# A change to a kernel

A Trainium2 kernel in Tile for eight cores. Each change is traced through the code before it is run; then its result is given, and at the end why.

## The inputs

From the reference program:

~~~python
kernel_name = 'mk_vit_tower_cls_d1_tok_img256_r4_722f26'
~~~

The reference program's inputs, by name, type and shape, before any split over the cores:

~~~text
x: bfloat16 [4, 64, 128, 64]
cls_tok: bfloat16 [1, 1, 64]
L0_tok_W: bfloat16 [64, 1152]
L0_attn_Wq: bfloat16 [64, 64]
L0_attn_bq: bfloat16 [64]
L0_attn_Wk: bfloat16 [64, 64]
L0_attn_bk: bfloat16 [64]
L0_attn_Wv: bfloat16 [64, 64]
L0_attn_bv: bfloat16 [64]
L0_attn_beta: bfloat16 [2]
L0_ffn_Wg: bfloat16 [64, 8]
L0_ffn_bg: bfloat16 [8]
L0_ffn_W1: bfloat16 [8, 64, 256]
L0_ffn_b1: bfloat16 [8, 256]
L0_ffn_W2: bfloat16 [8, 256, 64]
L0_ffn_b2: bfloat16 [8, 64]
~~~

## The kernel

This version passes the check below.

~~~python
import math
import ml_dtypes
import numpy as np
import concourse.bass as bass
import concourse.tile as tile
from concourse import mybir
BF = mybir.dt.bfloat16
F32 = mybir.dt.float32
ALU = mybir.AluOpType
ACT = mybir.ActivationFunctionType
AX = mybir.AxisListType
EPS = 1e-5
SCALES = (24.0, 720.0)
C_ID, C_AVG, C_CEN, C_I2, C_BSEL, C_END = 0, 128, 256, 320, 384, 512
LOGIT_BOUND = 60.0
def input_shard_spec():
    return {"x": (("core_a", "core_b"), None, None, None)}
def _bf(a):
    return np.ascontiguousarray(a.astype(ml_dtypes.bfloat16))
def _dft():
    c = np.zeros((36, 32))
    t = np.arange(16)
    rows = [np.cos(2 * np.pi * f * t / 16) / 4 for f in range(9)]
    rows += [-np.sin(2 * np.pi * f * t / 16) / 4 * (0 < f < 8) for f in range(9)]
    for q in range(2):
        for f in range(18):
            for jh in range(2):
                for h in range(2):
                    for j in range(4):
                        c[q * 18 + f, q * 16 + jh * 8 + j * 2 + h] = rows[f][8 * h + 4 * jh + j]
    return _bf(c)
def _consts():
    c = np.zeros((128, C_END))
    c[:, C_ID:C_ID + 128] = np.eye(128)
    c[:, C_AVG:C_AVG + 128] = np.kron(np.eye(2), np.ones((64, 64)) / 64.0)
    cen = np.eye(64) - np.ones((64, 64)) / 64.0
    c[:, C_CEN:C_CEN + 64] = np.concatenate([cen, cen], 0)
    c[:, C_I2:C_I2 + 64] = np.concatenate([np.eye(64), np.eye(64)], 0)
    for p in (65, 66):
        c[0, C_BSEL + p] = 1
    for p in (67, 68):
        c[1, C_BSEL + p] = 1
    return _bf(c)
def _trig(pos, first):
    pos = np.asarray(pos, np.float64)
    r = [np.full(pos.shape, first)]
    for T in SCALES:
        r += [np.cos(2 * np.pi * pos / T), np.sin(2 * np.pi * pos / T)]
    return np.stack(r)
def _tables():
    col = np.arange(512)
    nh, k, v = col // 256, (col // 64) % 4, col % 64
    out = []
    for half in range(2):
        own = 1 + v * 16 + half * 8 + nh * 4 + k
        oth = 1 + v * 16 + (1 - half) * 8 + nh * 4 + k
        out.append(np.concatenate([_trig(np.concatenate([own, [0], oth]), 1.0),
                                   _trig(np.concatenate([own, [0]]), 0.0)], 1))
    return _bf(np.stack(out))
def _sel():
    s = np.zeros((2, 128, 2), np.float32)
    s[0, :, 0] = 1.0
    s[1, :, 1] = 1.0
    return s
def kernel(tc: tile.TileContext, ins: dict, outs: list) -> None:
    nc = tc.nc
    out = outs[0]
    x = ins["x"]
    pe, dve, act, pool, sp = nc.tensor, nc.vector, nc.scalar, nc.gpsimd, nc.sync
    fdr = nc.inline_tensor(_dft(), name="dftc")
    cdr = nc.inline_tensor(_consts(), name="cst")
    tdr = nc.inline_tensor(_tables(), name="trig")
    sdr = nc.inline_tensor(_sel(), name="stab")
    with (
        tc.sbuf_pool(name="sb", bufs=1) as sb,
        tc.sbuf_pool(name="wk", bufs=2) as wk,
        tc.psum_pool(name="pb", bufs=2) as pb,
        tc.psum_pool(name="ps", bufs=3) as ps,
        tc.psum_pool(name="pa", bufs=1) as pa,
        tc.manual_schedule(),
    ):
        def big():
            return pb.tile([128, 1024], F32, tag="big", name="big")
        def small():
            return ps.tile([128, 512], F32, tag="small", name="small")
        def acc():
            return pa.tile([128, 512], F32, tag="acc", name="acc")
        row = lambda d: d.rearrange("(o p) -> o p", o=1)
        col = lambda d: d.rearrange("(p o) -> p o", o=1)
        act.preload_act_table_set("natural_log_exp_and_others")
        wf = sb.tile([36, 32, 64], BF, name="wf")
        dft = sb.tile([36, 32], BF, name="dft")
        cst = sb.tile([128, C_END], BF, name="cst")
        wq = sb.tile([64, 64], BF, name="wq")
        wkt = sb.tile([64, 64], BF, name="wkt")
        for q in range(2):
            act.dma_start(out=wf[q * 18:q * 18 + 18],
                          in_=ins["L0_tok_W"][q * 32:q * 32 + 32, :].rearrange("i (f c) -> f i c", c=64))
        half_s = sp.partition_id() % 2
        beta = sb.tile([2, 1], BF, name="beta")
        xt = [sb.tile([128, 8, 4, 64], BF, name=f"xt{g}") for g in range(2)]
        xh = x[0].rearrange("c (hf m jh j) v -> hf jh c m (j v)", hf=2, jh=2, j=4)
        own_src = xh[bass.ds(half_s, 1)].rearrange("a jh c m f -> (a jh) c m f")
        oth_src = xh[bass.ds(1 - half_s, 1)].rearrange("a jh c m f -> (a jh) c m f")
        def xload(g, src):
            for jh in range(2):
                sp.dma_start(out=xt[g][jh * 64:jh * 64 + 64].rearrange("p m j v -> p m (j v)"), in_=src[jh])
        w1 = sb.tile([128, 8, 256], BF, name="w1")
        w2 = sb.tile([128, 8, 2, 64], BF, name="w2")
        xn2t = sb.tile([128, 514], BF, name="xn2t")
        qt = sb.tile([128, 514], BF, name="qt")
        kt = sb.tile([128, 1026], BF, name="kt")
        warm = sb.tile([128, 512], BF, name="warm")
        dve.memset(warm[:], 0.0)
        dve.memset(kt[64:128, :], 0.0)
        dve.memset(w1[64:128].rearrange("p e h -> p (e h)"), 0.0)
        dve.memset(qt[64:128, :], 0.0)
        dve.memset(xn2t[64:128, :], 0.0)
        xload(0, own_src)
        half_row = lambda t, c0, c1: t[bass.ds(half_s, 1), :, c0:c1].rearrange("a r c -> (a r) c")
        sel = sb.tile([128, 2], F32, name="sel")
        tq = sb.tile([69, 513], BF, name="tq")
        sp.dma_start(out=sel[:], in_=half_row(sdr, 0, 2))
        sp.dma_start(out=cst[:], in_=cdr[:, :])
        xload(1, oth_src)
        sp.dma_start(out=tq[64:69, :], in_=half_row(tdr, 1025, 1538))
        sp.dma_start(out=kt[64:69, 0:1025], in_=half_row(tdr, 0, 1025))
        sp.dma_start(out=w1[0:64], in_=ins["L0_ffn_W1"][:, :, :].rearrange("e d h -> d e h"))
        sp.dma_start(out=w1[64:65].rearrange("p e h -> p (e h)"),
                     in_=ins["L0_ffn_b1"][:, :].rearrange("(o e) h -> o (e h)", o=1))
        sp.dma_start(out=w2[:].rearrange("p e c d -> p e (c d)"),
                     in_=ins["L0_ffn_W2"][:, :, :].rearrange("e (p c) d -> p e (c d)", c=2))
        padt = sb.tile([64, 64], BF, name="padt")
        blk8 = sb.tile([64, 8, 64], BF, name="blk8")
        et = [sb.tile([128, 4, 64], BF, name=f"et{g}") for g in range(2)]
        etp = [sb.tile([128, 64], BF, name=f"etp{g}") for g in range(2)]
        ut = [[sb.tile([128, 257], BF, name=f"ut{g}{nh}") for nh in range(2)] for g in range(2)]
        wvv = sb.tile([64, 64], BF, name="wvv")
        bq = sb.tile([64, 1], BF, name="bq")
        wva = sb.tile([69, 65], BF, name="wva")
        clsb = sb.tile([1, 64], BF, name="clsb")
        wg = sb.tile([65, 8], BF, name="wg")
        b2 = sb.tile([8, 64], BF, name="b2")
        pool.dma_start(out=dft[:], in_=fdr[:, :])
        pool.dma_start(out=beta[:], in_=col(ins["L0_attn_beta"][:]))
        pool.dma_start(out=wq[:], in_=ins["L0_attn_Wq"][:, :])
        pool.dma_start(out=wkt[:], in_=ins["L0_attn_Wk"][:, :])
        pool.dma_start(out=padt[:], in_=x[0, :, 127, :])
        pool.dma_start(out=blk8[:].rearrange("p j v -> p (j v)"), in_=x[0, :, 64:72, :].rearrange("c j v -> c (j v)"))
        pool.dma_start(out=bq[:], in_=col(ins["L0_attn_bq"][:]))
        pool.dma_start(out=ut[0][1][0:64, 256:257], in_=col(ins["cls_tok"][0, 0]))
        pool.dma_start(out=wvv[:], in_=ins["L0_attn_Wv"][:, :])
        halfrow = sb.tile([1, 128], BF, name="halfrow")
        eps = sb.tile([128, 1], F32, name="eps")
        mhalf = sb.tile([128, 4], F32, name="mhalf")
        auw = sb.tile([64, 66], BF, name="auw")
        onec = sb.tile([64, 1], F32, name="onec")
        dve.memset(eps[:], EPS)
        dve.memset(halfrow[:], 0.5)
        dve.memset(onec[:], 1.0)
        dve.memset(mhalf[:], -0.5)
        dve.memset(auw[:], 0.0)
        dve.memset(ut[0][0][:, 256:257], 0.0)
        dve.memset(ut[0][1][64:128, 256:257], 0.0)
        dve.memset(wva[:], 0.0)
        dve.memset(wva[64:65, 64:65], 1.0)
        pool.dma_start(out=wva[64:65, 0:64], in_=row(ins["L0_attn_bv"][:]))
        pool.dma_start(out=clsb[:], in_=ins["cls_tok"][0])
        pool.dma_start(out=wg[0:64], in_=ins["L0_ffn_Wg"][:, :])
        pool.dma_start(out=wg[64:65], in_=row(ins["L0_ffn_bg"][:]))
        pool.dma_start(out=b2[:], in_=ins["L0_ffn_b2"][:, :])
        ops = [acc()]
        def fill(n, cols=512, dst=None):
            for _ in range(n):
                pe.matmul((ops[0] if dst is None else dst)[:, 0:cols], lhsT=warm[:, 0:128], rhs=warm[:, 0:cols], start=True, stop=True,
                          skip_group_check=True)
        fill(6)
        wps = [small(), small()]
        weff = sb.tile([128, 4, 128], BF, name="weff")
        wdst = weff[:].rearrange("p j (h q i i2) -> p i2 (j h) q i", h=2, q=2, i2=2)
        for b in range(2):
            for i in range(8):
                ii = 2 * (8 * b + i)
                pe.matmul(wps[b][:, i * 32:i * 32 + 32], lhsT=wf[:, ii:ii + 2, :].rearrange("p a c -> p (a c)"),
                          rhs=dft[:], start=True, stop=True)
        fill(3)
        for b in range(2):
            wsrc = wps[b][:, 0:256].rearrange("p (i q jh t) -> p jh t q i", i=8, q=2, jh=2)
            for i2 in range(2):
                for jh in range(2):
                    d = wdst[jh * 64:jh * 64 + 64, i2, :, :, 8 * b:8 * b + 8]
                    s_ = wsrc[i2 * 64:i2 * 64 + 64, jh]
                    if b:
                        act.copy(d, s_)
                    else:
                        dve.tensor_copy(d, s_)
        sa = auw[:, 0:64]
        uq = sb.tile([128, 2], F32, name="uq")
        ausq = sb.tile([64, 66], F32, name="ausq")
        aus = sb.tile([64, 1], F32, name="aus")
        flag = sb.tile([1, 1], mybir.dt.int32, name="flag")
        dve.tensor_scalar(auw[0:2, 65:66], beta[:], math.sqrt(2.0) / 64.0, None, ALU.mult)
        def conv(g, u, part):
            for j in range(4):
                s = dict(start=(j == 0), stop=(j == 3))
                if part == 0:
                    pe.matmul(u[0][:, 0:320], lhsT=weff[:, j, :], rhs=xt[g][:, 0:5, j, :], **s)
                elif part == 1:
                    pe.matmul(u[1][:, 0:256], lhsT=weff[:, j, :], rhs=xt[g][:, 4:8, j, :], **s)
                else:
                    pe.matmul(u[1][:, 256:320], lhsT=weff[:, j, :], rhs=et[g][:, j, :], start=(j == 0), stop=False)
                    pe.matmul(u[1][:, 256:320], lhsT=weff[:, j, :], rhs=etp[g][:], start=False, stop=(j == 3))
        def tok_copy(g, u, nh, r):
            p = slice(r * 64, r * 64 + 64)
            (act.copy if nh == 0 or (g and r == 0) else dve.tensor_copy)(ut[g][nh][p, 0:256], u[nh][p, r * 64:r * 64 + 256])
        def edge(g):
            for jh in range(2):
                p = slice(jh * 64, jh * 64 + 64)
                dve.tensor_scalar(etp[g][p, :], padt[:], sel[0:64, 1 - g:2 - g], None, ALU.mult)
                dve.tensor_scalar(et[g][p].rearrange("p j v -> p (j v)"),
                                  blk8[:, jh * 4:jh * 4 + 4, :].rearrange("p j v -> p (j v)"), sel[0:64, g:g + 1], None,
                                  ALU.mult)
        W = (257, 256)
        sq = [sb.tile([128, W[g]], BF, name=f"sq{g}") for g in range(2)]
        rstd = [sb.tile([128, W[g]], F32, name=f"rstd{g}") for g in range(2)]
        K0 = (0, 513)
        def center(g, hc):
            for r in range(2):
                pe.matmul(hc[r * 64:r * 64 + 64, 0:W[g]], lhsT=cst[:, C_CEN:C_CEN + 64],
                          rhs=ut[g][r][:, 0:W[g]], start=True, stop=True)
        def square(g, hc):
            act.activation(sq[g][:], hc[:, 0:W[g]], ACT.Square)
        def rms(g, var):
            pe.matmul(var[:, 0:W[g]], lhsT=cst[:, C_AVG:C_AVG + 128], rhs=sq[g][:], start=True, stop=True)
            act.activation(rstd[g][:], var[:, 0:W[g]], ACT.Ln, bias=eps[:])
            act.activation(rstd[g][:], rstd[g][:], ACT.Exp, scale=-0.5)
        def scale(g, hc):
            dve.tensor_tensor(kt[0:64, K0[g]:K0[g] + 256], hc[0:64, 0:256], rstd[g][0:64, 0:256], ALU.mult)
            dve.tensor_tensor(kt[0:64, K0[g] + 256:K0[g] + 256 + W[g]], hc[64:128, 0:W[g]], rstd[g][64:128, :], ALU.mult)
        edge(0)
        u0 = [big(), big()]
        conv(0, u0, 0)
        conv(0, u0, 1)
        aps = small()
        pe.matmul(aps[0:64, 0:64], lhsT=wq[:], rhs=wkt[:], start=True, stop=True)
        pe.matmul(aps[0:64, 64:65], lhsT=wkt[:], rhs=bq[:], start=True, stop=True)
        conv(0, u0, 2)
        for r in range(2):
            tok_copy(0, u0, 0, r)
        dve.tensor_scalar(sa, aps[0:64, 0:64], 0.125, None, ALU.mult)
        dve.tensor_scalar(auw[:, 64:65], aps[0:64, 64:65], 1.0 / 64.0, None, ALU.mult)
        for r in range(2):
            tok_copy(0, u0, 1, r)
        act.activation(ausq[:], auw[:], ACT.Square, accum_out=aus[:])
        hc0 = small()
        center(0, hc0)
        pe.matmul(aps[0:1, 66:67], lhsT=aus[:], rhs=onec[:], start=True, stop=True)
        pe.matmul(aps[:, 65:66], lhsT=cst[0:2, C_BSEL:C_BSEL + 128], rhs=beta[:], start=True, stop=True)
        square(0, hc0)
        dve.tensor_scalar(flag[:], aps[0:1, 66:67], LOGIT_BOUND ** 2 / (3.0 * 64.0 ** 2), None, ALU.is_le)
        safe = nc.values_load(flag[0:1, 0:1], engines=[mybir.EngineType.PE, mybir.EngineType.Activation,
                                                       mybir.EngineType.DVE])
        dve.tensor_scalar(uq[0:64, 0:1], aps[0:64, 64:65], 0.125, None, ALU.mult)
        dve.tensor_copy(uq[64:69, 1:2], aps[64:69, 65:66])
        edge(1)
        var0 = small()
        rms(0, var0)
        u1 = [big(), big()]
        for part in range(3):
            conv(1, u1, part)
        wvp = ps.tile([64, 64], BF, tag="small", name="wvp")
        pe.transpose(wvp[:], wvv[:], cst[0:64, C_ID:C_ID + 64])
        dve.tensor_scalar(qt[64:69, 0:513], tq[64:69, :], uq[64:69, 1:2], None, ALU.mult)
        fill(1)
        tok_copy(1, u1, 0, 0)
        tok_copy(1, u1, 0, 1)
        tok_copy(1, u1, 1, 0)
        scale(0, hc0)
        tok_copy(1, u1, 1, 1)
        g0, g1 = small(), small()
        pe.matmul(g0[0:64, 0:256], lhsT=sa, rhs=kt[0:64, 0:256], start=True, stop=True)
        pe.matmul(g1[0:64, 0:257], lhsT=sa, rhs=kt[0:64, 256:513], start=True, stop=True)
        act.activation(qt[0:64, 0:256], g0[0:64, 0:256], ACT.Identity, bias=uq[0:64, 0:1])
        dve.tensor_copy(wva[0:64, 0:64], wvp[:])
        dve.tensor_scalar(qt[0:64, 256:513], g1[0:64, 0:257], uq[0:64, 0:1], None, ALU.add)
        hc1 = small()
        center(1, hc1)
        square(1, hc1)
        fill(1)
        def maxima():
            var = small()
            rms(1, var)
            scale(1, hc1)
            neg = sb.tile([128, 128], BF, name="neg")
            dve.tensor_scalar(neg[:], cst[:, C_ID:C_ID + 128], -1.0, None, ALU.mult)
            mxr = sb.tile([128, 4], F32, name="mxr")
            mxb = sb.tile([128, 4], BF, name="mxb")
            lastp = small()
            for k in range(4):
                s = big()
                qs = slice(k * 128, k * 128 + 128)
                pe.matmul(s[:, 0:512], lhsT=qt[:, qs], rhs=kt[:, 0:512], start=True, stop=True)
                pe.matmul(s[:, 512:1024], lhsT=qt[:, qs], rhs=kt[:, 512:1024], start=True, stop=True)
                pe.matmul(lastp[:, k:k + 1], lhsT=qt[:, qs], rhs=kt[:, 1024:1025], start=True, stop=True)
                dve.reduce_max(mxr[:, k:k + 1], s[:], AX.X)
            dve.tensor_tensor(mxb[:], mxr[:], lastp[:, 0:4], ALU.max)
            s = big()
            pe.matmul(s[0:1, 0:512], lhsT=qt[:, 512:513], rhs=kt[:, 0:512], start=True, stop=True)
            pe.matmul(s[0:1, 512:1024], lhsT=qt[:, 512:513], rhs=kt[:, 512:1024], start=True, stop=True)
            pe.matmul(lastp[0:1, 4:5], lhsT=qt[:, 512:513], rhs=kt[:, 1024:1025], start=True, stop=True)
            cmx = sb.tile([1, 1], F32, name="cmx")
            dve.reduce_max(cmx[:], s[0:1, :], AX.X)
            dve.tensor_tensor(cmx[:], cmx[:], lastp[0:1, 4:5], ALU.max)
            mrp = small()
            for k in range(4):
                pe.matmul(mrp[64:65, k * 128:k * 128 + 128], lhsT=mxb[:, k:k + 1], rhs=neg[:], start=True, stop=True)
            dve.tensor_copy(qt[64:65, 0:512], mrp[64:65, :])
            dve.tensor_scalar(qt[64:65, 512:513], cmx[:], -1.0, None, ALU.mult)
        with tc.If(safe == 0):
            maxima()
        vsb = sb.tile([128, 8, 65], BF, name="vsb")
        kcol = [j * 128 if j < 4 else j * 128 + 1 for j in range(8)]
        def values(g):
            vps = small()
            for j in range(4):
                c0 = kcol[g * 4 + j]
                pe.matmul(vps[:, j * 65:j * 65 + 65], lhsT=kt[0:69, c0:c0 + 128], rhs=wva[:], start=True, stop=True)
            dve.tensor_copy(vsb[:, g * 4:g * 4 + 4].rearrange("p j d -> p (j d)"), vps[:, 0:260])
        qv = qt[:, 0:512].rearrange("p (nh k v) -> p k nh v", nh=2, k=4)
        def scores(hf, g, parts=1):
            s = big()
            p = wk.tile([128, 4, 256], BF, name=f"p{hf}{g}", bufs=1)
            for j in range(4):
                c0 = kcol[g * 4 + j]
                pe.matmul(s[:, j * 256:j * 256 + 256], lhsT=kt[:, c0:c0 + 128], rhs=qv[:, 2 * hf:2 * hf + 2],
                          start=True, stop=True)
                if (j + 1) % (4 // parts) == 0:
                    a = j + 1 - 4 // parts
                    act.activation(p[:, a:j + 1].rearrange("p a b -> p (a b)"), s[:, a * 256:j * 256 + 256], ACT.Exp)
            return p
        def pv(hf, g, p):
            for kk in range(2):
                for j in range(4):
                    pe.matmul(ops[hf][:, kk * 65:kk * 65 + 65], lhsT=p[:, j, kk * 128:kk * 128 + 128],
                              rhs=vsb[:, g * 4 + j, :], start=(g == 0 and j == 0 and kk == 0), stop=(g == 1 and j == 3),
                              skip_group_check=True)
        ktcb = sb.tile([69, 128], BF, name="ktcb")
        pool.tensor_copy(ktcb[:], kt[0:69, 512:513].to_broadcast([69, 128]))
        half = sb.tile([128, 128], BF, name="half")
        pool.tensor_scalar(half[:], cst[:, C_ID:C_ID + 128], 0.5, None, ALU.mult)
        h2 = sb.tile([128, 5, 64], F32, name="h2")
        mine = sb.tile([128, 5, 64], BF, name="mine")
        wts = sb.tile([128, 5, 8], F32, name="wts")
        wtb = sb.tile([128, 5, 8], BF, name="wtb")
        mv = [sb.tile([128, 3, 2], F32, name=f"mv{hf}") for hf in range(2)]
        vcb = sb.tile([128, 65], BF, name="vcb")
        pc = sb.tile([128, 4], F32, name="pc")
        dg = [sb.tile([128, 128], BF, name=f"dg{k}") for k in range(4)]
        hres = sb.tile([128, 4, 64], F32, name="hres")
        def cls_key():
            cps = small()
            for k in range(4):
                for nh in range(2):
                    c0 = nh * 256 + k * 64
                    pe.matmul(cps[nh * 64:nh * 64 + 64, 65 + k:66 + k], lhsT=qt[:, c0:c0 + 64], rhs=kt[:, 512:513],
                              start=True, stop=True)
            pe.matmul(cps[:, 0:65], lhsT=ktcb[:], rhs=wva[:], start=True, stop=True)
            act.activation(pc[:], cps[:, 65:69], ACT.Exp)
            return cps
        def cls_diag(cps):
            dve.tensor_copy(vcb[:], cps[:, 0:65])
            for k in range(2):
                dve.tensor_scalar(dg[k][:], cst[:, C_ID:C_ID + 128], pc[:, k:k + 1], None, ALU.mult)
            for k in range(2, 4):
                pool.tensor_scalar(dg[k][:], cst[:, C_ID:C_ID + 128], pc[:, k:k + 1], None, ALU.mult)
        def pv_cls(hf):
            for kk in range(2):
                pe.matmul(ops[hf][:, kk * 65:kk * 65 + 65], lhsT=dg[2 * hf + kk][:], rhs=vcb[:], start=False, stop=False,
                          skip_group_check=True)
        def residual():
            hrp = small()
            for k in range(4):
                for nh in range(2):
                    pe.matmul(hrp[nh * 64:nh * 64 + 64, k * 64:k * 64 + 64], lhsT=ut[0][nh][:, k * 64:k * 64 + 64],
                              rhs=cst[:, C_I2:C_I2 + 64], start=True, stop=True)
            dve.tensor_copy(hres[:].rearrange("p k d -> p (k d)"), hrp[:, 0:256])
        pt = {}
        var1 = small()
        rms(1, var1)
        cps = cls_key()
        pt[0, 0] = scores(0, 0)
        pt[1, 0] = scores(1, 0)
        scale(1, hc1)
        values(0)
        cls_diag(cps)
        pool.memset(xn2t[64:65, :], 1.0)
        pool.memset(mv[1][:, 2, :], 1.0)
        pool.memset(mine[:, 4, :], 0.0)
        residual()
        pt[0, 1] = scores(0, 1)
        values(1)
        pv(0, 0, pt[0, 0])
        pv_cls(0)
        pt[1, 1] = scores(1, 1)
        ops.append(small())
        pv(1, 0, pt[1, 0])
        cq = small()
        for j in range(8):
            pe.matmul(cq[:, j:j + 1], lhsT=kt[0:69, kcol[j]:kcol[j] + 128], rhs=qt[0:69, 512:513], start=True, stop=True)
        pe.matmul(cq[0:1, 8:9], lhsT=kt[0:69, 512:513], rhs=qt[0:69, 512:513], start=True, stop=True)
        pq = sb.tile([128, 9], BF, name="pq")
        act.activation(pq[:, 0:8], cq[:, 0:8], ACT.Exp)
        act.activation(pq[0:1, 8:9], cq[0:1, 8:9], ACT.Exp)
        pv(0, 1, pt[0, 1])
        pv_cls(1)
        st = [sb.tile([128, 3, 6], F32, name=f"st{hf}") for hf in range(2)]
        def ln2(hf):
            rinv = sb.tile([128, 3], F32, name=f"rinv{hf}")
            ov = ops[hf][:, 0:130].rearrange("p (k d) -> p k d", k=2)
            dve.reciprocal(rinv[:, 0:2], ov[:, :, 64])
            if hf:
                dve.reciprocal(rinv[0:1, 2:3], cq[0:1, 128:129])
            for i in range(2):
                dve.scalar_tensor_tensor(h2[:, 2 * hf + i, :], ov[:, i, 0:64], rinv[:, i:i + 1], hres[:, 2 * hf + i, :],
                                         ALU.mult, ALU.add)
            if hf:
                dve.scalar_tensor_tensor(h2[0:1, 4, :], cq[0:1, 64:128], rinv[0:1, 2:3], clsb[:], ALU.mult, ALU.add)
        def ln2_stats(hf):
            part = [slice(0, 128), slice(0, 128), slice(0, 1)][0:2 + hf]
            for i, p in enumerate(part):
                dve.bn_stats(st[hf][p, i, :], h2[p, 2 * hf + i, :])
            for i, p in enumerate(part):
                dve.bn_aggr(mv[hf][p, i, :], st[hf][p, i, :])
        def ln2_rstd(hf):
            n = 2 + hf
            rs = sb.tile([128, 3], F32, name=f"rs{hf}")
            if hf == 0:
                act.activation(rs[:, 0:n], mv[hf][:, 0:n, 1], ACT.Ln, bias=eps[:])
                act.activation(rs[:, 0:n], rs[:, 0:n], ACT.Exp, scale=-0.5)
            else:
                dve.tensor_scalar(rs[:, 0:n], mv[hf][:, 0:n, 1], EPS, None, ALU.add)
                pool.tensor_tensor(rs[:, 0:n], rs[:, 0:n], mhalf[:, 0:n], ALU.pow)
            return rs
        xn2 = [[sb.tile([128, 64], BF, name=f"xn2{hf}{i}") for i in range(3)] for hf in range(2)]
        def ln2_apply(hf, rs):
            m = mv[hf]
            for i in range(2):
                dve.tensor_scalar(xn2[hf][i][:], h2[:, 2 * hf + i, :], m[:, i, 0:1], rs[:, i:i + 1],
                                  ALU.subtract, ALU.mult)
            if hf:
                dve.tensor_scalar(xn2[1][2][0:1, :], h2[0:1, 4, :], m[0:1, 2, 0:1], rs[0:1, 2:3],
                                  ALU.subtract, ALU.mult)
        def ln2_turn(hf):
            tp = ps.tile([64, 512], BF, tag="small", name="tp")
            for i in range(2):
                pe.transpose(tp[:, i * 128:i * 128 + 128], xn2[hf][i][:], cst[:, C_ID:C_ID + 128])
            if hf:
                pe.transpose(tp[:, 256:257], xn2[1][2][0:1, :], cst[0:1, C_ID:C_ID + 1])
            w = 257 if hf else 256
            return lambda: dve.tensor_copy(xn2t[0:64, hf * 256:hf * 256 + w], tp[:, 0:w])
        def gate(hf):
            n = 3 if hf else 2
            lg = small()
            if hf:
                dve.memset(lg[:, 16:24], 0.0)
            for i in range(n):
                lh = xn2t[0:65, 512:513] if i == 2 else xn2t[0:65, (2 * hf + i) * 128:(2 * hf + i + 1) * 128]
                m = 1 if i == 2 else 128
                pe.matmul(lg[0:m, i * 8:i * 8 + 8], lhsT=lh, rhs=wg[:], start=True, stop=True)
            lgv = lg[:, 0:n * 8].rearrange("p (n e) -> p n e", e=8)
            m8 = sb.tile([128, 3, 8], F32, name=f"m8{hf}")
            for i in range(n):
                dve.max(m8[:, i, :], lg[:, i * 8:i * 8 + 8])
            sm = sb.tile([128, 3], F32, name=f"sm{hf}")
            dve.tensor_tensor(sm[:, 0:n], m8[:, 0:n, 0], m8[:, 0:n, 1], ALU.add)
            dd = sb.tile([128, 3, 8], F32, name=f"dd{hf}")
            dve.scalar_tensor_tensor(dd[:, 0:n], sm[:, 0:n].unsqueeze(2).to_broadcast([128, n, 8]), -0.5, lgv,
                                     ALU.mult, ALU.add)
            mk = sb.tile([128, 3, 8], F32, name=f"mk{hf}")
            dve.tensor_tensor(mk[:, 0:n], lgv, m8[:, 0:n, 1:2].to_broadcast([128, n, 8]), ALU.is_ge)
            return dd, mk, n
        def gate_tanh(hf, dd, mk, n):
            th = sb.tile([128, 3, 8], F32, name=f"th{hf}")
            act.activation(th[:, 0:n], dd[:, 0:n], ACT.Tanh)
            dve.scalar_tensor_tensor(wts[:, 2 * hf:2 * hf + n], th[:, 0:n], 1.0, mk[:, 0:n], ALU.add, ALU.mult)
            dve.tensor_copy(wtb[:, 2 * hf:2 * hf + n], wts[:, 2 * hf:2 * hf + n])
        def gate_weights(hf):
            wp = small()
            wt = sb.tile([8, 257], BF, name=f"wt{hf}")
            for i in range(2):
                pe.matmul(wp[0:8, i * 128:i * 128 + 128], lhsT=wtb[:, 2 * hf + i, :], rhs=half[:], start=True, stop=True)
            if hf:
                pe.matmul(wp[0:8, 256:257], lhsT=wtb[0:1, 4, :], rhs=half[0:1, 0:1], start=True, stop=True)
                wcb = sb.tile([128, 8], BF, name="wcb")
                pe.matmul(wp[:, 264:272], lhsT=halfrow[:], rhs=wtb[0:1, 4, :], start=True, stop=True)
                dve.tensor_copy(wcb[:], wp[:, 264:272])
            w = 257 if hf else 256
            dve.tensor_copy(wt[:, 0:w], wp[0:8, 0:w])
            return (wt, wcb) if hf else (wt,)
        ln2(0)
        ln2_stats(0)
        rs0 = ln2_rstd(0)
        pv(1, 1, pt[1, 1])
        for j in range(8):
            pe.matmul(cq[0:1, 64:129], lhsT=pq[:, j:j + 1], rhs=vsb[:, j, :], start=(j == 0), stop=False)
        pe.matmul(cq[0:1, 64:129], lhsT=pq[0:1, 8:9], rhs=vcb[0:1, :], start=False, stop=True)
        ln2(1)
        hp0 = big()
        fill(4, dst=hp0)
        ln2_apply(0, rs0)
        ln2_turn(0)()
        ln2_stats(1)
        rs1 = ln2_rstd(1)
        class Experts:
            def __init__(self, hf):
                self.hf, self.cols = hf, slice(hf * 256, hf * 256 + 256)
                self.z = sb.tile([128, 2, 8, 64], BF, name=f"z{hf}")
                self.hb = {}
            def up(self, ep, hp=None):
                hp = big() if hp is None else hp
                for i in range(4):
                    e, c = ep * 2 + i // 2, i % 2
                    pe.matmul(hp[:, i * 256:i * 256 + 256], lhsT=w1[:, e, c::2], rhs=xn2t[:, self.cols],
                              start=True, stop=True)
                hb = wk.tile([128, 4, 256], BF, name="hb", bufs=3)
                act.activation(hb[:].rearrange("p a b -> p (a b)"), hp[:], ACT.Gelu)
                self.hb[ep] = hb
            def down(self, ep):
                hf, hb = self.hf, self.hb[ep]
                if ep == 0:
                    self.f = acc()
                y = small()
                yv = y[:, 0:256].rearrange("p (k e d) -> p k e d", k=2, e=2)
                for i in range(4):
                    e, c = ep * 2 + i // 2, i % 2
                    for kk in range(2):
                        pe.matmul(yv[:, kk, i // 2, :], lhsT=hb[:, i, kk * 128:kk * 128 + 128], rhs=w2[:, e, c, :],
                                  start=(i == 0 and kk == 0), stop=(c == 1), skip_group_check=True)
                es = slice(ep * 2, ep * 2 + 2)
                dve.tensor_tensor(self.z[:, :, es, :], yv,
                                  wts[:, 2 * hf:2 * hf + 2, es].unsqueeze(3).to_broadcast([128, 2, 2, 64]), ALU.mult)
            def fv(self):
                return self.f[:, 0:128].rearrange("p (k d) -> p k d", k=2)
            def add(self, ep):
                for e in range(ep * 2, ep * 2 + 2):
                    pe.matmul(self.fv(), lhsT=half[:], rhs=self.z[:, :, e, :], start=(e == 0), stop=(e == 5),
                              skip_group_check=True)
            def last_up(self):
                self.hl = []
                for i in range(2):
                    hp = small()
                    for c in range(2):
                        pe.matmul(hp[:, c * 256:c * 256 + 256], lhsT=w1[:, 6 + i, c::2], rhs=xn2t[:, self.cols],
                                  start=True, stop=True)
                    hb = wk.tile([128, 2, 256], BF, name="hl", bufs=4)
                    act.activation(hb[:].rearrange("p a b -> p (a b)"), hp[:], ACT.Gelu)
                    self.hl.append(hb)
            def residual(self):
                hf = self.hf
                self.r = sb.tile([128, 2, 64], F32, name=f"r{hf}")
                self.wh = sb.tile([128, 2, 8], F32, name=f"wh{hf}")
                dve.tensor_scalar(self.wh[:], wts[:, 2 * hf:2 * hf + 2, :], 0.5, None, ALU.mult)
                dve.tensor_tensor(self.r[:], self.fv(), h2[:, 2 * hf:2 * hf + 2, :], ALU.add)
            def last_down(self):
                hf = self.hf
                for i in range(2):
                    y = small()
                    for c in range(2):
                        for kk in range(2):
                            pe.matmul(y[:, kk * 64:kk * 64 + 64], lhsT=self.hl[i][:, c, kk * 128:kk * 128 + 128],
                                      rhs=w2[:, 6 + i, c, :], start=(c == 0 and kk == 0), stop=(c == 1),
                                      skip_group_check=True)
                    dst = mine[:, 2 * hf:2 * hf + 2, :] if i else self.r
                    for kk in range(2):
                        dve.scalar_tensor_tensor(dst[:, kk, :], y[:, kk * 64:kk * 64 + 64], self.wh[:, kk, 6 + i:7 + i],
                                                 self.r[:, kk, :], ALU.mult, ALU.add)
            def bias(self, wt):
                for kk in range(2):
                    pe.matmul(self.f[:, kk * 64:kk * 64 + 64], lhsT=wt[:, kk * 128:kk * 128 + 128], rhs=b2[:],
                              start=False, stop=False, skip_group_check=True)
        def cls_up():
            hp = small()
            for i in range(16):
                pe.matmul(hp[:, i:i + 1], lhsT=w1[0:65, i // 2, i % 2::2], rhs=xn2t[0:65, 512:513], start=True, stop=True)
            hcb = sb.tile([128, 16], BF, name="hcb")
            act.activation(hcb[:], hp[:, 0:16], ACT.Gelu)
            return hcb
        def cls_down(hcb, wt, wcb):
            hw = sb.tile([128, 8, 2], BF, name="hw")
            dve.tensor_tensor(hw[:], hcb[:].rearrange("p (e c) -> p e c", c=2),
                              wcb[:].unsqueeze(2).to_broadcast([128, 8, 2]), ALU.mult)
            fc = small()
            pe.matmul(fc[0:1, 0:64], lhsT=wt[:, 256:257], rhs=b2[:], start=True, stop=False)
            for i in range(16):
                e, c = i // 2, i % 2
                pe.matmul(fc[0:1, 0:64], lhsT=hw[:, e, c:c + 1], rhs=w2[:, e, c, :], start=False, stop=(i == 15))
            dve.tensor_tensor(mine[0:1, 4, :], fc[0:1, 0:64], h2[0:1, 4, :], ALU.add)
        x0, x1 = Experts(0), Experts(1)
        x0.up(0, hp0)
        gt0 = gate(0)
        x0.up(1)
        gate_tanh(0, *gt0)
        ln2_apply(1, rs1)
        x0.up(2)
        x0.down(0)
        ln2_turn(1)()
        x0.last_up()
        x0.down(1)
        gw0 = gate_weights(0)
        x1.up(0)
        x0.add(0)
        x0.bias(*gw0)
        gt1 = gate(1)
        x0.down(2)
        x0.add(1)
        x1.up(1)
        gate_tanh(1, *gt1)
        hcb = cls_up()
        x0.add(2)
        x0.residual()
        x1.up(2)
        x0.last_down()
        x1.down(0)
        gw1 = gate_weights(1)
        x1.last_up()
        x1.down(1)
        x1.add(0)
        x1.bias(gw1[0])
        cls_down(hcb, *gw1)
        x1.down(2)
        x1.add(1)
        x1.add(2)
        x1.residual()
        x1.last_down()
        every = sb.tile([128, 8, 5, 64], BF, name="every")
        with tc.collective(replica_groups=[list(range(8))], shared_outs=[every[:]], sems=1) as cc:
            (recv,) = cc.sems
            cc.remote_dma_broadcast_einops(every[:].rearrange("p r k d -> p r (k d)"),
                                           mine[:].rearrange("p k d -> p (k d)"),
                                           remote_sem=recv, repeat="R p f -> S p R f")
            cc.wait_inc(recv, 16, acquire=[every[:]])
        ov = out[:, 1:1025, :].rearrange("b (v hf nh k) d -> hf nh v b (k d)", hf=2, nh=2, k=4)
        ev = every[:, :, 0:4, :].rearrange("p (b hf) k d -> p hf b (k d)", hf=2)
        for nh in range(2):
            for hf in range(2):
                (sp if nh else act).dma_start(out=ov[hf, nh], in_=ev[nh * 64:nh * 64 + 64, hf])
        sp.dma_start(out=out[:, 0, :].rearrange("(o b) d -> o b d", o=1), in_=every[0:1, 0:8:2, 4, :])
~~~

## The check

Each version is built for the chip and then run in the instruction-level simulator with its race detector on. The run must end, and the outputs must be finite and agree with the reference within bounds. A version can fail by a data race, a semaphore race, a deadlock, NaN or inf, wrong values, a read of memory that it has not written, or a refusal by the build. The simulator fills memory that was never written with NaN and refuses most reads of bytes that still belong to an earlier tile. Tile gives a tile its slot at its first write; tiles of one tag take their slots in the order in which the code first writes them, while other ready work may be reordered; a deadlock over slots is found when the kernel is built.

## Change 1, to the kernel above

~~~diff
--- before.py
+++ after.py
@@ -404,6 +404,7 @@
         pt[1, 1] = scores(1, 1)
         ops.append(small())
         pv(1, 0, pt[1, 0])
+        pv(0, 1, pt[0, 1])
         cq = small()
         for j in range(8):
             pe.matmul(cq[:, j:j + 1], lhsT=kt[0:69, kcol[j]:kcol[j] + 128], rhs=qt[0:69, 512:513], start=True, stop=True)
@@ -411,7 +412,6 @@
         pq = sb.tile([128, 9], BF, name="pq")
         act.activation(pq[:, 0:8], cq[:, 0:8], ACT.Exp)
         act.activation(pq[0:1, 8:9], cq[0:1, 8:9], ACT.Exp)
-        pv(0, 1, pt[0, 1])
         pv_cls(1)
         st = [sb.tile([128, 3, 6], F32, name=f"st{hf}") for hf in range(2)]
         def ln2(hf):
@@ -497,25 +497,17 @@
             w = 257 if hf else 256
             dve.tensor_copy(wt[:, 0:w], wp[0:8, 0:w])
             return (wt, wcb) if hf else (wt,)
-        ln2(0)
-        ln2_stats(0)
-        rs0 = ln2_rstd(0)
-        pv(1, 1, pt[1, 1])
-        for j in range(8):
-            pe.matmul(cq[0:1, 64:129], lhsT=pq[:, j:j + 1], rhs=vsb[:, j, :], start=(j == 0), stop=False)
-        pe.matmul(cq[0:1, 64:129], lhsT=pq[0:1, 8:9], rhs=vcb[0:1, :], start=False, stop=True)
-        ln2(1)
-        hp0 = big()
-        fill(4, dst=hp0)
-        ln2_apply(0, rs0)
-        ln2_turn(0)()
-        ln2_stats(1)
-        rs1 = ln2_rstd(1)
         class Experts:
             def __init__(self, hf):
                 self.hf, self.cols = hf, slice(hf * 256, hf * 256 + 256)
                 self.z = sb.tile([128, 2, 8, 64], BF, name=f"z{hf}")
                 self.hb = {}
+                self.f = None if hf else acc()
+                self.last = 5 if hf else 7
+            def fill(self, n):
+                for _ in range(n):
+                    pe.matmul(self.f[:, 128:512], lhsT=warm[:, 0:128], rhs=warm[:, 0:384], start=True, stop=True,
+                              skip_group_check=True)
             def up(self, ep, hp=None):
                 hp = big() if hp is None else hp
                 for i in range(4):
@@ -527,8 +519,6 @@
                 self.hb[ep] = hb
             def down(self, ep):
                 hf, hb = self.hf, self.hb[ep]
-                if ep == 0:
-                    self.f = acc()
                 y = small()
                 yv = y[:, 0:256].rearrange("p (k e d) -> p k e d", k=2, e=2)
                 for i in range(4):
@@ -542,18 +532,22 @@
             def fv(self):
                 return self.f[:, 0:128].rearrange("p (k d) -> p k d", k=2)
             def add(self, ep):
+                self.f = acc() if self.f is None else self.f
                 for e in range(ep * 2, ep * 2 + 2):
-                    pe.matmul(self.fv(), lhsT=half[:], rhs=self.z[:, :, e, :], start=(e == 0), stop=(e == 5),
+                    pe.matmul(self.fv(), lhsT=half[:], rhs=self.z[:, :, e, :], start=(e == 0), stop=(e == self.last),
                               skip_group_check=True)
+                if ep == 3:
+                    hf = self.hf
+                    dve.tensor_tensor(mine[:, 2 * hf:2 * hf + 2, :], self.fv(), h2[:, 2 * hf:2 * hf + 2, :], ALU.add)
             def last_up(self):
+                hp = big()
+                for i in range(4):
+                    pe.matmul(hp[:, i * 256:i * 256 + 256], lhsT=w1[:, 6 + i // 2, i % 2::2], rhs=xn2t[:, self.cols],
+                              start=True, stop=True)
                 self.hl = []
                 for i in range(2):
-                    hp = small()
-                    for c in range(2):
-                        pe.matmul(hp[:, c * 256:c * 256 + 256], lhsT=w1[:, 6 + i, c::2], rhs=xn2t[:, self.cols],
-                                  start=True, stop=True)
-                    hb = wk.tile([128, 2, 256], BF, name="hl", bufs=4)
-                    act.activation(hb[:].rearrange("p a b -> p (a b)"), hp[:], ACT.Gelu)
+                    hb = wk.tile([128, 2, 256], BF, name=f"hl{i}", bufs=1)
+                    act.activation(hb[:].rearrange("p a b -> p (a b)"), hp[:, i * 512:i * 512 + 512], ACT.Gelu)
                     self.hl.append(hb)
             def residual(self):
                 hf = self.hf
@@ -585,28 +579,51 @@
             hcb = sb.tile([128, 16], BF, name="hcb")
             act.activation(hcb[:], hp[:, 0:16], ACT.Gelu)
             return hcb
-        def cls_down(hcb, wt, wcb):
+        def cls_down(hcb, wcb):
             hw = sb.tile([128, 8, 2], BF, name="hw")
             dve.tensor_tensor(hw[:], hcb[:].rearrange("p (e c) -> p e c", c=2),
                               wcb[:].unsqueeze(2).to_broadcast([128, 8, 2]), ALU.mult)
             fc = small()
-            pe.matmul(fc[0:1, 0:64], lhsT=wt[:, 256:257], rhs=b2[:], start=True, stop=False)
-            for i in range(16):
-                e, c = i // 2, i % 2
-                pe.matmul(fc[0:1, 0:64], lhsT=hw[:, e, c:c + 1], rhs=w2[:, e, c, :], start=False, stop=(i == 15))
-            dve.tensor_tensor(mine[0:1, 4, :], fc[0:1, 0:64], h2[0:1, 4, :], ALU.add)
-        x0, x1 = Experts(0), Experts(1)
+            for e in range(8):
+                pe.matmul(fc[:, 0:2], lhsT=w2[:, e].rearrange("p c d -> p (c d)"), rhs=hw[:, e, :], start=(e == 0),
+                          stop=(e == 7))
+            vc = sb.tile([128, 1], BF, name="vc")
+            for c in range(2):
+                dve.tensor_copy(vc[c * 64:c * 64 + 64, :], fc[c * 64:c * 64 + 64, c:c + 1])
+            return vc
+        def cls_out(vc, wt):
+            fr = small()
+            pe.matmul(fr[0:1, 0:64], lhsT=wt[:, 256:257], rhs=b2[:], start=True, stop=False)
+            pe.matmul(fr[0:1, 0:64], lhsT=vc[:], rhs=cst[:, C_I2:C_I2 + 64], start=False, stop=True)
+            dve.tensor_tensor(mine[0:1, 4, :], fr[0:1, 0:64], h2[0:1, 4, :], ALU.add)
+        ln2(0)
+        ln2_stats(0)
+        rs0 = ln2_rstd(0)
+        pv(1, 1, pt[1, 1])
+        for j in range(8):
+            pe.matmul(cq[0:1, 64:129], lhsT=pq[:, j:j + 1], rhs=vsb[:, j, :], start=(j == 0), stop=False)
+        pe.matmul(cq[0:1, 64:129], lhsT=pq[0:1, 8:9], rhs=vcb[0:1, :], start=False, stop=True)
+        ln2(1)
+        x0 = Experts(0)
+        hp0 = big()
+        fill(4, dst=hp0)
+        ln2_apply(0, rs0)
+        ln2_turn(0)()
+        ln2_stats(1)
+        rs1 = ln2_rstd(1)
         x0.up(0, hp0)
         gt0 = gate(0)
         x0.up(1)
+        ln2_apply(1, rs1)
         gate_tanh(0, *gt0)
-        ln2_apply(1, rs1)
+        x0.fill(2)
         x0.up(2)
         x0.down(0)
         ln2_turn(1)()
-        x0.last_up()
+        x0.up(3)
         x0.down(1)
         gw0 = gate_weights(0)
+        x1 = Experts(1)
         x1.up(0)
         x0.add(0)
         x0.bias(*gw0)
@@ -616,17 +633,18 @@
         x1.up(1)
         gate_tanh(1, *gt1)
         hcb = cls_up()
+        x0.down(3)
         x0.add(2)
-        x0.residual()
         x1.up(2)
-        x0.last_down()
         x1.down(0)
+        x0.add(3)
         gw1 = gate_weights(1)
         x1.last_up()
         x1.down(1)
+        vc = cls_down(hcb, gw1[1])
         x1.add(0)
         x1.bias(gw1[0])
-        cls_down(hcb, *gw1)
+        cls_out(vc, gw1[0])
         x1.down(2)
         x1.add(1)
         x1.add(2)
~~~

### Trace

1. The diff, in order.
 - `pv(0, 1, pt[0, 1])` moves ahead of `cq = small()` (`ops[0]`, tag acc; cq, tag small).
 - The `ln2(0)` to `rs1` block moves below the definitions.
 - `Experts.__init__` takes `acc()` for half 0, None for half 1, and sets `self.last`. A `fill` method writes `f[:, 128:512]`.
 - `down` loses its `acc()`. `add` creates f when None, stops at `self.last`, and for ep 3 writes `mine`.
 - `last_up` uses one `big()` and tiles hl0/hl1 with bufs=1.
 - `cls_down` gives `vc` through `fc[:, 0:2]`; `cls_out` writes `fr` and `mine[0:1, 4, :]`.
 - The driver swaps `ln2_apply(1, rs1)` with `gate_tanh(0)`, adds `x0.fill(2)`, uses up/down/add(3) for x0, drops x0's residual and last_down, and delays x1.

2. The earlier `pv(0, 1)`. It reads `pt[0, 1]` and `vsb` slots 4 to 7, made by `scores(0, 1)` and `values(1)`, both earlier. Do its start flags hurt? `start=(g == 0 and ...)` is false for g=1, so it adds onto `ops[0]` after `pv(0, 0)` and `pv_cls(0)`. `ops[1]` is a small tile in its own bank, so its open group is untouched. `cq` is first written after `ops[1]`, as before. This one closes.

3. The acc tag has one slot. First holder: `ops[0]`, last read in `ln2(0)`. Second: x0.f, whose first write is now `x0.fill(2)`, emitted after `ln2(0)`, `pv(1,1)` and `fill(4, dst=hp0)`; that last fill goes to hp0, not `ops[0]`. Third: x1.f, first written in `x1.add(0)`. Can x1 ask for the slot before x0 lets go? x0's last access is the DVE add in `x0.add(3)`, which stands before `gw1`, `x1.last_up()` and `x1.add(0)`. No cycle: every release depends only on earlier code. The slot order is ops[0], x0.f, x1.f.

4. Does `x0.fill` spoil the sum? It writes columns 128 to 511 with `start=True`, which per the Trainium skill's PSUM page clears the has_written bits of the whole bank in the written quadrants. The only calls come before `x0.add(0)`, so no partial sum exists yet. Then e=0 starts by clearing and overwriting columns 0:128; e=1, the bias and e=2 to 7 find their bits set and add. One check within this: `bias` writes each 64-column half, both already written by e=0. `stop` comes at e=7 for x0 and e=5 for x1, the last matmul each issues into f. Columns 128:512 are never read.

5. Values of half 0. `down(3)` writes `z[:, :, 6:8, :]` with y times `wts`; `add(3)` multiplies by `half`, that is 0.5, as for the other experts. The old path used `wh`, also 0.5 times `wts`. `mine[:, 0:2]` becomes f + h2, equal to the old r plus the two scaled experts. The DVE op takes one PSUM input and one SBUF input, shape [128, 2, 64], which is legal. z for x1 experts 6 and 7 stays unwritten, but `x1.add` reaches only e=5. Nothing unwritten is read.

6. hb has 3 slots. Writes: x0.up 0, 1, 2, then up 3 reuses slot 0, whose reader `x0.down(0)` stands before it. x1.up(0) reuses slot 1 after `x0.down(1)`. x1.up(1) reuses slot 2 after `x0.down(2)`. x1.up(2) reuses slot 0 after `x0.down(3)`. Is that last one really placed so? The driver shows `x0.down(3)`, `x0.add(2)`, `x1.up(2)`. Yes. hl0 and hl1 are allocated once, by x1 only.

7. big has 2 slots: hp0, up1, up2, up3, x1.up0, up1, up2, then last_up. Each is freed by its own Gelu, emitted right after its matmuls, before the second next tile. last_up: i=0..3 writes columns 0, 256, 512, 768, each within one bank; Gelu i reads 512 columns, experts 6 and 7 in order, with c inside. `hl[i][:, c, ...]` matches `last_down`. ACT order is gelu0, gelu1, tanh0, gelu2, gelu3; PE `up(2)` needs gelu0 and `up(3)` needs gelu1 and `down(0)`. All precede.

8. small has 3 slots. Order from the block: tp0, lg0, y0, tp1, y1, wp0, lg1, y2, cls hp, y3, x1 y0, wp1, x1 y1, fc, fr, x1 y2, then two y. cq and `ops[1]` are read out by `ln2(1)`, before tp0. Is any tile read late, across three later ones? lg is read only inside `gate`; wp inside `gate_weights`; hp by the Gelu in `cls_up`; fc by the two copies in `cls_down`. None is held, so the code order is itself a valid execution of slots and engines.

9. The swapped pair. `ln2_apply(1, rs1)` on DVE waits for Pool's pow into rs1, whose inputs come from the earlier `ln2_stats(1)`. `gate_tanh(0)` needs ACT's tanh on dd. Neither result feeds the other. `x0.down(0)` multiplies by `wts` after `gate_tanh(0)`. `ln2_turn(1)` writes `xn2t` columns 256:513, while `x0.up(3)` reads 0:256.

10. The class token. fc[(c d), c'] = sum over e and p of w2[p,e,c,d] * hw[p,e,c']. Wanted are the entries with c' = c. The copies take partitions 0:64 from column 0 and 64:128 from column 1, so every row of vc is written, on matching partitions. Are the shapes right? lhsT `w2[:, e]` flattened is [128, 128], rhs `hw[:, e, :]` is [128, 2], out [128, 2]. In `cls_out`, C_I2 stacks two identities, so vc.T times it gives vc[d] + vc[64+d], the old sum over c. The bias row uses `wt[:, 256:257]` (0.5 included) and `wcb` carries 0.5 through `halfrow`. bf16 rounding of vc is of the size already taken by `mine`. `start` on the first matmul and `stop` on the second form one group in one bank.

11. Ordering of `mine`. Pool's memset of `mine[:, 4, :]` precedes `cls_out`; x1's rows 2:4 come from `last_down`, with `x1.residual()` making r and wh first. The broadcast follows all of them. `x1.bias` follows `x1.add(0)`, so f exists there.

12. Names: `Experts` and its closures are defined before use; the method `fill` is reached only as `x0.fill`, while `fill(4, dst=hp0)` still means the function. New SBUF is vc plus one hl pair in place of four hl slots, a net fall.

13. Forecast: the riskiest new access is `x0.fill(2)` in the bank that later accumulates. It is closed by its place before `x0.add(0)`, whose e=0 matmul carries `start=True`, and by `ln2(0)` reading `ops[0]` earlier. No fault was found; a pass is expected.

Verdict before the run: it passes the check (chance of passing: 88 in 100).

### Result

The version passed the check.

## Why change 1 passed

A near version read memory that it had not written, or went out of bounds:

~~~text
concourse.bass_interp.WorkerFailure: Worker process crashed during simulation: 1 (exit code 1), 2 (exit code 1), 3 (exit code 1), 4 (exit code 1), 5 (exit code 1), 6 (exit code 1), 7 (exit code 1), 8 (exit code 1)
Worker 1 raised RuntimeError: Attempt to read data for psum tensor acc_557 (id: 34) accessed memory that's potentially conflicting with
- acc_192 (line 87, id: 1)
(The other workers' errors are in this exception's `raised`, and on stderr.)
~~~

From that version to this one:

~~~diff
--- before.py
+++ after.py
@@ -503,9 +503,9 @@
                 self.z = sb.tile([128, 2, 8, 64], BF, name=f"z{hf}")
                 self.hb = {}
-                self.f = acc()
+                self.f = None if hf else acc()
                 self.last = 5 if hf else 7
             def fill(self, n):
                 for _ in range(n):
-                    pe.matmul(self.f[:, 128:512], lhsT=warm[:, 0:128], rhs=warm[:, 0:384], start=False, stop=False,
+                    pe.matmul(self.f[:, 128:512], lhsT=warm[:, 0:128], rhs=warm[:, 0:384], start=True, stop=True,
                               skip_group_check=True)
             def up(self, ep, hp=None):
@@ -533,4 +533,5 @@
                 return self.f[:, 0:128].rearrange("p (k d) -> p k d", k=2)
             def add(self, ep):
+                self.f = acc() if self.f is None else self.f
                 for e in range(ep * 2, ep * 2 + 2):
                     pe.matmul(self.fv(), lhsT=half[:], rhs=self.z[:, :, e, :], start=(e == 0), stop=(e == self.last),
~~~

The easiest place to break was the first write into `x0.f`. The acc tag has `bufs=1`, and `x0.f` follows `ops[0]`, whose `fill` matmuls wrote all 512 columns; `pv(0, 0)`, by its own `start=True`, then cleared the bank's written bits, and the `pv` and `pv_cls` matmuls left them set only on columns 0 to 129. The first write is `x0.fill(2)` to `self.f[:, 128:512]`, a range nothing else in `x0.f` writes.

In the near version those matmuls carried `start=False, stop=False`. By the Trainium skill's PSUM page, a matmul without `first_mm` adds where the written bit is set, as it still was on columns 128 and 129, so the simulator treats it as a read of the old contents. Its message says a read for `acc_557` conflicts with `acc_192`; these are likely `x0.f` and `ops[0]`. Here `start=True, stop=True` makes each fill an overwrite.

That start also clears the bank's bits, which is harmless: both fills precede `x0.add(0)`, whose e=0 matmul starts the sum itself, and `x0` gets no later fill.

Delaying `acc()` for half 1 into `add` is likely not the cure, since a slot is taken at the first write. `x1.f` is first written in `x1.add(0)`, after `x0.add(3)` has read `x0.f`. The two edits were not run separately.

On a chip. No chip run of this version is shown, and a pass in the simulator leaves that open.

The trace in hindsight. The forecast was right, and steps 3 and 4 carried it: the slot order of the acc tag, and the fills standing before `x0.add(0)`. Step 4 is incomplete: it weighs `start=True` only as a threat to the sum and never notes that the same flag keeps the fill from reading columns left by `ops[0]`, the point on which the near version failed. Step 13 likewise credits only the e=0 matmul and `ln2(0)`. The pass settles the slot orders of steps 6 to 8 and the class-token algebra of step 10 for the simulator. No step rested on left-out lines.

To carry over. When filler matmuls are moved into a PSUM tile that reuses an earlier tile's slot, check that the first matmul into that bank, on the quadrants written, has `start=True`, and that no fill with it falls between the matmuls of an accumulation in that bank.
